# Softmax-denominator round trip (load sums, store and spread reciprocals) moved to the ACT queue for six of eight units, with a new step schedule

A Trainium2 kernel in raw Bass, reviewed for correctness before it was run.

## The reference

~~~python
import numpy as np
import jax
import jax.numpy as jnp
def _softmax(x, axis=-1):
    return jax.nn.softmax(x, axis=axis)
def _gelu(x):
    return jax.nn.gelu(x, approximate=True)
def _silu(x):
    return jax.nn.silu(x)
def _sigmoid(x):
    return jax.nn.sigmoid(x)
def _layernorm(x, axis=-1, eps=1e-05):
    m = jnp.mean(x, axis=axis, keepdims=True)
    v = jnp.var(x, axis=axis, keepdims=True)
    return (x - m) / jnp.sqrt(v + eps)
def _scatter_add(tgt, idx, src, axis=0):
    return tgt.at[idx].add(src)
def _segment_sum(src, seg, n):
    return jax.ops.segment_sum(src, seg, n)
kernel_name = 'mk_seq_preln_d1_jaxref_r4_5c7816'
def setup_inputs(seed: int=0):
    np.random.seed(seed)
    _w = jnp.asarray
    def _L0_attn_setup():
        import jax, jax.numpy as jnp
        import numpy as np
        B, S, H = (2, 512, 512)
        NH, HD = (16, H // 16)
        WINDOW = 256
        THETA = 10000.0
        EPS = 1e-06
        def rmsnorm(x, w):
            var = jnp.mean(jnp.square(x), axis=-1, keepdims=True)
            return x * jax.lax.rsqrt(var + EPS) * w
        def rope(x, cos, sin):
            d2 = x.shape[-1] // 2
            x1, x2 = (x[..., :d2], x[..., d2:])
            c = cos[None, :, None, :]
            s = sin[None, :, None, :]
            return jnp.concatenate([x1 * c - x2 * s, x2 * c + x1 * s], axis=-1)
        key = jax.random.key(seed)
        k1, k2, k3 = jax.random.split(key, 3)
        sc = 1.0 / np.sqrt(H)
        return {'hidden_states': jax.random.normal(k1, (B, S, H), dtype=jnp.float32), 'Wqkv': jax.random.normal(k2, (H, 3 * H), dtype=jnp.float32) * sc, 'q_norm_w': jnp.ones((H,), dtype=jnp.float32), 'k_norm_w': jnp.ones((H,), dtype=jnp.float32), 'Wo': jax.random.normal(k3, (H, H), dtype=jnp.float32) * sc}
    _L0_attn_in = _L0_attn_setup()
    def _L0_ffn_setup():
        import jax, jax.numpy as jnp
        import numpy as np
        def ternary_quantize(t, threshold, scale):
            return jnp.where(t > threshold, scale, jnp.where(t < -threshold, -scale, 0.0)).astype(t.dtype)
        key = jax.random.key(seed)
        k1, k2, k3 = jax.random.split(key, 3)
        B, S, D = (4, 1024, 512)
        x = jax.random.normal(k1, (B, S, D), dtype=jnp.float32)
        weight = jax.random.normal(k2, (D, D), dtype=jnp.float32) * 0.02
        rram_variation = jax.random.normal(k3, (D, D), dtype=jnp.float32) * 0.05
        return {'x': x, 'weight': weight, 'rram_variation': rram_variation}
    _L0_ffn_in = _L0_ffn_setup()
    _d = {'L0_attn_hidden_states': _L0_attn_in['hidden_states'], 'L0_attn_Wqkv': _L0_attn_in['Wqkv'], 'L0_attn_q_norm_w': _L0_attn_in['q_norm_w'], 'L0_attn_k_norm_w': _L0_attn_in['k_norm_w'], 'L0_attn_Wo': _L0_attn_in['Wo'], 'L0_ffn_weight': _L0_ffn_in['weight'], 'L0_ffn_rram_variation': _L0_ffn_in['rram_variation']}
    _x0 = _d['L0_attn_hidden_states']
    _d['L0_attn_hidden_states'] = jax.random.normal(jax.random.fold_in(jax.random.key(seed), 1), (1, 2048, 512), dtype=_x0.dtype)
    del _x0
    return _d
def reference(L0_attn_hidden_states, L0_attn_Wqkv, L0_attn_q_norm_w, L0_attn_k_norm_w, L0_attn_Wo, L0_ffn_weight, L0_ffn_rram_variation):
    def _L0_attn_ref(hidden_states, Wqkv, q_norm_w, k_norm_w, Wo):
        import jax, jax.numpy as jnp
        import numpy as np
        B, S, H = (2, 512, 512)
        NH, HD = (16, H // 16)
        WINDOW = 256
        THETA = 10000.0
        EPS = 1e-06
        def rmsnorm(x, w):
            var = jnp.mean(jnp.square(x), axis=-1, keepdims=True)
            return x * jax.lax.rsqrt(var + EPS) * w
        def rope(x, cos, sin):
            d2 = x.shape[-1] // 2
            x1, x2 = (x[..., :d2], x[..., d2:])
            c = cos[None, :, None, :]
            s = sin[None, :, None, :]
            return jnp.concatenate([x1 * c - x2 * s, x2 * c + x1 * s], axis=-1)
        b, s, h = hidden_states.shape
        qkv = hidden_states @ Wqkv
        q, k, v = jnp.split(qkv, 3, axis=-1)
        q = rmsnorm(q, q_norm_w)
        k = rmsnorm(k, k_norm_w)
        q = q.reshape(b, s, NH, HD)
        k = k.reshape(b, s, NH, HD)
        v = v.reshape(b, s, NH, HD)
        inv_freq = 1.0 / THETA ** (jnp.arange(0, HD, 2, dtype=jnp.float32) / HD)
        freqs = jnp.arange(s, dtype=jnp.float32)[:, None] * inv_freq[None, :]
        cos, sin = (jnp.cos(freqs), jnp.sin(freqs))
        q = rope(q, cos, sin)
        k = rope(k, cos, sin)
        q_idx = jnp.arange(s)[:, None]
        k_idx = jnp.arange(s)[None, :]
        mask = (q_idx >= k_idx) & (q_idx - k_idx <= WINDOW - 1)
        scale = 1.0 / np.sqrt(HD)
        scores = jnp.einsum('bqhd,bkhd->bhqk', q, k) * scale
        scores = jnp.where(mask[None, None, :, :], scores, jnp.float32(-jnp.inf))
        probs = jax.nn.softmax(scores, axis=-1)
        o = jnp.einsum('bhqk,bkhd->bqhd', probs, v).reshape(b, s, h)
        return o @ Wo
    def _L0_ffn_ref(x, weight, rram_variation):
        import jax, jax.numpy as jnp
        import numpy as np
        def ternary_quantize(t, threshold, scale):
            return jnp.where(t > threshold, scale, jnp.where(t < -threshold, -scale, 0.0)).astype(t.dtype)
        TH_X, SC_X = (0.33, 0.5)
        TH_W, SC_W = (0.2, 0.6)
        x_q = ternary_quantize(x, TH_X, SC_X)
        w_q = ternary_quantize(weight, TH_W, SC_W)
        w_rram = w_q + rram_variation
        return jnp.einsum('bsd,od->bso', x_q, w_rram)
    x = L0_attn_hidden_states
    x = x + _L0_attn_ref(_layernorm(x, axis=-1), L0_attn_Wqkv, L0_attn_q_norm_w, L0_attn_k_norm_w, L0_attn_Wo)
    x = x + _L0_ffn_ref(_layernorm(x, axis=-1), L0_ffn_weight, L0_ffn_rram_variation)
    return x
_drawn_inputs = setup_inputs
def setup_inputs(seed=0):
    import zlib
    import numpy as np
    out = dict(_drawn_inputs(seed))
    spreads = {'L0_attn_q_norm_w': (1.0, 0.2), 'L0_attn_k_norm_w': (1.0, 0.2)}
    factors = {}
    for name, (base, spread) in spreads.items():
        noise = np.random.default_rng([zlib.crc32(name.encode()), seed]).standard_normal(out[name].shape)
        drawn = base * np.exp(spread * noise) if base else spread * noise
        out[name] = jnp.asarray(drawn.astype(out[name].dtype))
    for name, factor in factors.items():
        out[name] = (out[name] * factor).astype(out[name].dtype)
    return out
~~~

## The kernel before

This version passed the check below.

Parts that the change does not touch are left out, as marked.

~~~python
from contextlib import ExitStack
import numpy as np
import concourse.bass as bass
from concourse import mybir
F32 = mybir.dt.float32
F32R = mybir.dt.float32r
BF16 = mybir.dt.bfloat16
U32 = mybir.dt.uint32
ALU = mybir.AluOpType
ACT = mybir.ActivationFunctionType
AX_X = mybir.AxisListType.X
P = 128
SEQ, DIM = 2048, 512
HEADS, HEAD_DIM = 16, 32
HALF = HEAD_DIM // 2
WINDOW = 256
TILES = SEQ // P
CHUNKS = DIM // P
GROUP = 512
GT = GROUP // P
GROUPS = SEQ // GROUP
PAIRS = TILES // 2
STEPS = HEADS * PAIRS
STACKED = 3 * HEAD_DIM
MAXROWS = 2
NSTACK = 3
ST_LAG = 10
PV_LAG = 11
NPT = 5
LN_EPS, RMS_EPS, THETA = 1e-5, 1e-6, 10000.0
SCALE = 1.0 / float(np.sqrt(HEAD_DIM))
TH_X, SC_X, TH_W, SC_W = 0.33, 0.5, 0.2, 0.6
LOWEST = -3.0e38
def build(nc, x_d, wqkv_d, qkw_d, wo_d, wf_d, rram_d, cos_d, sin_d, ident_d, out_d):
    ctx = ExitStack()
    with ctx:
        def sb(name, shape, dt=F32):
            return ctx.enter_context(nc.sbuf_tensor(name, shape, dt))
        def steps(name):
            return ctx.enter_context(nc.semaphore(name))
        sum_scr = nc.dram_tensor("sum_scr", [2, HEADS, SEQ // 2], F32, kind="Internal").ap()
        rec_scr = nc.dram_tensor("rec_scr", [2, HEADS, SEQ // 2], F32, kind="Internal").ap()
        qk_scr = nc.dram_tensor("qk_scr", [2, HEADS, 3, HEAD_DIM, SEQ], F32, kind="Internal").ap()
        zero_scr = nc.dram_tensor("zero_scr", [P - STACKED, SEQ], F32, kind="Internal").ap()
        ones_scr = nc.dram_tensor("ones_scr", [P - STACKED, SEQ], F32, kind="Internal").ap()
        region_w = sb("region_w", [P, 12288], F32R)
        wqk = region_w[:, 0:8192].rearrange("p (s k n) -> p s k n", s=2, k=CHUNKS)
        wv = region_w[:, 8192:12288].rearrange("p (s k n) -> p s k n", s=2, k=CHUNKS)
        q_stack = [region_w[:, 4096 * i:4096 * i + SEQ] for i in range(NSTACK)]
        k_stack = [region_w[:, 4096 * i + SEQ:4096 * i + 2 * SEQ] for i in range(NSTACK)]
        o_split = [region_w[:, 4096 * i:4096 * (i + 1)].rearrange("p (s c t) -> p s c t", s=2, c=CHUNKS)
                   for i in ((HEADS - 3) % NSTACK, (HEADS - 2) % NSTACK)]
# ... lines 53 to 82 left out
        v_raw = stage_w[:, :, :].rearrange("p i (a n) -> p (i a) n", a=2)
        rec_bc = sb("rec_bc", [P, SEQ])
        last_n = rec_bc[:, :].rearrange("p (i t) -> p i t", i=4)
        diag = sb("diag", [P, 2, GROUP])
        ident = sb("ident", [P, P])
# ... lines 88 to 102 left out
        w_fold = region_m[:, 4096:5120].rearrange("p (i n) -> p i n", i=2)
        sums = sb("sums", [P, 2, 32])
        recs = sb("recs", [P, 2, 32])
        psum = ctx.enter_context(nc.psum_tensor("psum", [P, 8, 512], F32))
        BANK_XT, BANK_SUMS, BANK_PAIR, BANK_RMS = 0, 1, 2, 6
        BANK_ST, BANK_O = 4, 6
        BANK_WO, BANK_XQ, BANK_FFN = 0, 7, 5
        NWO = 5
# ... lines 111 to 130 left out
        a_rows = [steps(f"a_rows{i}") for i in range(2)]
        a_stage = [steps(f"a_stage{i}") for i in range(2)]
        a_sums, a_recs, a_bc = steps("a_sums"), steps("a_recs"), steps("a_bc")
        a_wraw = [steps(f"a_wraw{i}") for i in range(2)]
        a_wraw2 = [steps(f"a_wraw2{i}") for i in range(2)]
        filled, score, merged, maxed = (steps(n) for n in ("filled", "score", "merged", "maxed"))
        m_high, m_low, m_tr, m_row = steps("m_high"), steps("m_low"), steps("m_tr"), steps("m_row")
        st, expd, selected, pv, staged = (steps(n) for n in ("st", "expd", "selected", "pv", "staged"))
        recd, o_done = steps("recd"), steps("o_done")
        wo_high, wo_low = steps("wo_high"), steps("wo_low")
        w_tern, w_tr, wf_high, wf_low = steps("w_tern"), steps("w_tr"), steps("wf_high"), steps("wf_low")
# ... lines 142 to 152 left out
        def pair_free(engine, n):
            if n < 2:
                return
            g, p = divmod(n - 2, 6)
            if p < 4:
                engine.wait_ge(roped, 4 * (4 * g + p) + 4)
                engine.wait_ge(squared, 8 * g + 2 * p + 2)
            else:
                engine.wait_ge(v_out, 4 * g + 2 * (p - 4) + 2)
        def qk_raw(p):
            if p < 2:
                return region_o[:, 1024 * p:1024 * (p + 1)].rearrange("p (k n) -> p k n", k=CHUNKS)
            return normed[:, 2 * p - 4:2 * p - 2, :].rearrange("p i (a n) -> p (i a) n", a=2)
        def w_halves(p):
            for half in range(2):
                yield (qk_raw(p).rearrange(
                           "c k (h x f) -> c x k h f", x=2, f=HALF)[:, half],
                       lambda s, half=half: wqk[:, s, :, 256 * p + P * half:256 * p + P * (half + 1)].rearrange(
                           "c k (h f) -> c k h f", f=HALF))
        def xt_bank(t):
            return (BANK_XT, BANK_RMS, BANK_RMS + 1, BANK_SUMS)[t] if t < GT else BANK_XT
        def high_buffer(n):
            return half_h[:, n % 4, :] if n < 8 * GROUPS - 4 else last_h[:, n % 4, :]
        def low_buffer(n):
            return normed[:, n % 4, :].bitcast(F32R) if n < 8 * GROUPS - 4 else last_n[:, n % 4, :].bitcast(F32R)
        def buffer_free(engine, n):
            if n < 8 * GROUPS - 4:
                if n // 4 - 1 >= 0:
                    engine.wait_ge(a_half[n % 4], 48 * (n // 4))
        def low_wait(engine, n):
            if n in LOW_DVE:
                engine.wait_ge(k_low, LOW_DVE.index(n) + 1)
            else:
                engine.wait_ge(q_low, n - sum(m < n for m in LOW_DVE) + 1)
        def half_from(h):
            return SEQ - GROUP if h == 0 else SEQ // 2
        def head_pair(n):
            return divmod(n, PAIRS)
        LOW_DVE = [8 * GROUPS - i for i in (8, 7, 4, 3)]
        M_TR = {4 * c + 5: c for c in range(2 * HEADS)}
        TERN = [36, 52, 68, 84]
        TERN_OPS = {t + 2 * i: (k, i) for k, t in enumerate(TERN) for i in range(4)}
        W_TR = {TERN[i // 2] + 8 + 6 * (i % 2): i for i in range(8)}
        STAGED = {4 * c + 5 + PV_LAG + 3 * (c == 0): c for c in range(2 * HEADS)}
        after = {2 * c + half: 32 * c + 29 + PV_LAG + 6 * half for c in range(CHUNKS) for half in range(2)}
        LOAD_SUMS = {n + 2: u for u, n in after.items()}
        RECIP = {n + 5 + 2 * (u % 2): u for u, n in after.items()}
        SPREAD = {n + 7 + 2 * (u % 2): u for u, n in after.items()}
        DIVIDE = {n + 10 + 3 * (u % 2) + 2 * q: 2 * u + q for u, n in after.items() for q in range(2)}
        EARLY_O = [STEPS - 3, STEPS + 1, STEPS + 5]
        SPLIT_O = [(0, 0), (0, 1), (0, 2), (1, 0), (1, 1), (1, 2), (0, 3), (1, 3)] + [
            (g, c) for g in (2, 3) for c in range(CHUNKS)]
        BY_DVE = (0, CHUNKS - 1)
        LATE_STORES = {6: 2, 12: 3, 18: 6, 22: 7}
        LAST = STEPS + 32
        WO_S = [16, 20, 24, 28]
        block = ctx.enter_context(nc.Block())
        @block.sync
        def _(eng):
            def load_x(g):
                for i in range(GT):
                    eng.dma_start(x_in[:, i, :], x_tiles[GT * g + i]).then_inc(a_x, 16)
            def load_wo(k):
                if k >= 2:
                    eng.wait_ge(wo_low, k - 1)
                eng.dma_start(stage_w[:, k % 2, 0:DIM], wo_d[P * k:P * (k + 1), :]).then_inc(a_wraw[k % 2], 16)
            def load_trig(g):
                cols = slice(GROUP * g, GROUP * (g + 1))
                eng.dma_start(trig[:, g % 2, 0, :], cos_d[:, cols]).then_inc(a_trig[g % 2], 16)
                eng.dma_start(trig[:, g % 2, 1, :], sin_d[:, cols]).then_inc(a_trig[g % 2], 16)
            def store_half(g, c):
                n = 8 * g + c
                qk, hg, half = c // 4, (c // 2) % 2, c % 2
                for s in range(3):
                    high = s != (1 if qk else 2)
                    if s == 0:
                        eng.wait_ge(q_high, n + 1)
                        low_wait(eng, n)
                    dst = qk_scr[qk, 8 * hg:8 * hg + 8, s, HALF * half:HALF * (half + 1),
                                 GROUP * g:GROUP * (g + 1)]
                    stored = a_half if n < 8 * GROUPS - 4 else a_last
                    eng.dma_start(dst, f32(high_buffer(n) if high else low_buffer(n))).then_inc(stored[n % 4], 16)
            load_x(0)
            eng.dma_start(ident[:, :], ident_d).then_inc(a_const, 16)
# ... lines 237 to 244 left out
            rest = P - STACKED
            eng.dma_start(zero_scr, rec_bc[0:rest, :]).then_inc(a_zero, 16)
            eng.dma_start(ones_scr[MAXROWS:rest, :], rec_bc[0:rest - MAXROWS, :]).then_inc(a_zero, 16)
            eng.wait_ge(const_set, 4)
            eng.dma_start(ones_scr[0:MAXROWS, :].rearrange("r (b t) -> (r b) t", t=P),
                                      ones[0:MAXROWS * SEQ // P, :]).then_inc(a_zero, 16)
            eng.wait_ge(xhat, GT)
            load_x(1)
# ... lines 253 to 270 left out
            def prepare_stack(i):
                eng.wait_ge(a_zero, 48)
                if i < 2:
                    eng.wait_ge(qk_mm, 8 * GROUPS)
                else:
                    eng.wait_ge(v_mm, TILES)
                eng.dma_start(f32(q_stack[i][STACKED:P, :]), zero_scr).then_inc(a_ones[i], 16)
                eng.dma_start(f32(k_stack[i][STACKED:P, :]), ones_scr).then_inc(a_ones[i], 16)
            def load_stack(h, half):
                i = h % NSTACK
                cols = slice(half_from(h), SEQ) if half else slice(0, half_from(h))
                if h >= NSTACK:
                    eng.wait_ge(st, TILES * (h - NSTACK) + TILES // 2 * (half + 1))
                    eng.dma_start(f32(q_stack[i][STACKED:STACKED + MAXROWS, cols]),
                                                        zero_scr[0:MAXROWS, cols]).then_inc(a_zeros[i][half], 16)
                for qk, stack in ((0, q_stack), (1, k_stack)):
                    eng.dma_start(f32(stack[i][0:STACKED, cols]),
                                                        qk_scr[qk, h].rearrange("s d t -> (s d) t")[:, cols]).then_inc(a_stack[i][half], 16)
            for i in range(2):
                eng.wait_ge(a_half[i], 48 * (2 * (GROUPS - 1)))
            for i in range(2):
                prepare_stack(i)
            load_stack(0, 0)
            for c in (0, 1, 4, 5):
                store_half(GROUPS - 1, c)
            for i in range(2):
                eng.wait_ge(a_half[i], 48 * (2 * GROUPS - 1))
                eng.wait_ge(a_last[i], 48)
            load_stack(0, 1)
            load_stack(1, 0)
            def load_x3(t):
                if t >= 4:
                    eng.wait_ge(x1_s, t - 3)
                eng.dma_start(x3[:, t % 4, :], x_tiles[t]).then_inc(a_x3[t % 4], 16)
            for s in range(LAST):
                if s in M_TR:
                    c = M_TR[s]
                    h, half = divmod(c, 2)
                    eng.wait_ge(m_row, c + 1)
                    dst = q_stack[h % NSTACK][STACKED:STACKED + MAXROWS, 1024 * half:1024 * (half + 1)]
                    eng.dma_start(f32(dst), f32(max_rows[:, c % 2, :])).then_inc(a_rows[c % 2], 16)
                if s == 6:
                    load_stack(1, 1)
                if s == 9:
                    prepare_stack(2)
                if s in (9, 10):
                    load_stack(2, s - 9)
                if s in LATE_STORES:
                    store_half(GROUPS - 1, LATE_STORES[s])
                if s == 30:
                    for i in range(2, 4):
                        eng.wait_ge(a_half[i], 48 * (2 * GROUPS - 1))
                        eng.wait_ge(a_last[i], 48)
                if s % PAIRS == 6 and NSTACK <= s // PAIRS + 2 < HEADS:
                    load_stack(s // PAIRS + 2, 0)
                if s % PAIRS == 2 and NSTACK <= s // PAIRS + 1 < HEADS:
                    load_stack(s // PAIRS + 1, 1)
                if s in STAGED:
                    c = STAGED[s]
                    h, half = divmod(c, 2)
                    eng.wait_ge(staged, c + 1)
                    tokens = slice(1024 * half, 1024 * (half + 1))
                    rows = HEAD_DIM * (h % 4)
                    dst = sum_scr[half, h, :].rearrange("(j e t) -> e j t", e=2, t=2 * P)
                    src = o_stage[HEAD_DIM:HEAD_DIM + 65:64, c % 2, :].rearrange("p (j t) -> p j t", t=2 * P)
                    eng.dma_start(dst, src).then_inc(a_stage[c % 2], 16)
                    for e in range(2):
                        dst = o_t[rows:rows + HEAD_DIM, h // 4, tokens].rearrange("p (j e t) -> p e j t", e=2, t=2 * P)
                        src = o_stage[64 * e:64 * e + HEAD_DIM, c % 2, :].rearrange("p (j t) -> p j t", t=2 * P)
                        eng.dma_start(dst[:, e], src).then_inc(a_stage[c % 2], 16)
                if s in SPREAD:
                    u = SPREAD[s]
                    c, half = divmod(u, 2)
                    eng.wait_ge(a_recs, 16 * (u + 1))
                    if 2 * (u - 2) + 1 >= 0:
                        eng.wait_ge(o_done, 2 * (u - 2) + 2)
                    eng.dma_start(
                        rec_bc[:, 1024 * half:1024 * (half + 1)],
                        rec_scr[half, 4 * c:4 * c + 4, :].rearrange("h (o t) -> h o t", o=1).to_broadcast(
                            [4, HEAD_DIM, SEQ // 2])).then_inc(a_bc, 16)
                if s in LOAD_SUMS:
                    u = LOAD_SUMS[s]
                    c, half = divmod(u, 2)
                    eng.wait_ge(a_stage[half], 48 * (4 * c + 4))
                    if u - 2 >= 0:
                        eng.wait_ge(recd, u - 1)
                    eng.dma_start(sums[:, u % 2, :], sum_scr[half, 4 * c:4 * c + 4, :].rearrange(
                        "h (i t) -> (h i) t", t=32)).then_inc(a_sums, 16)
                if s in RECIP:
                    u = RECIP[s]
                    c, half = divmod(u, 2)
                    eng.wait_ge(recd, u + 1)
                    eng.dma_start(rec_scr[half, 4 * c:4 * c + 4, :].rearrange("h (i t) -> (h i) t", t=32),
                                              recs[:, u % 2, :]).then_inc(a_recs, 16)
                if s in (STEPS + PV_LAG + 2, STEPS + PV_LAG + 4):
                    eng.wait_ge(expd, 2 * STEPS)
                    eng.wait_ge(selected, 2 * STEPS - HEADS)
                    eng.wait_ge(pv, STEPS // 2)
                    for t in ((0, 1) if s == STEPS + PV_LAG + 2 else (2, 3)):
                        load_x3(t)
                if s + 6 in WO_S[2:]:
                    load_wo(WO_S.index(s + 6))
                if s + 8 in TERN:
                    k = TERN.index(s + 8)
                    if k == 0:
                        eng.wait_ge(wo_low, 4)
                    if k >= 2:
                        eng.wait_ge(w_tern, 4 * (k - 2) + 4)
                    eng.dma_start(stage_w[:, k % 2, 0:DIM], wf_d[P * k:P * (k + 1), :]).then_inc(a_wraw2[k % 2], 16)
                    eng.dma_start(stage_w[:, k % 2, DIM:2 * DIM], rram_d[P * k:P * (k + 1), :]).then_inc(a_wraw2[k % 2], 16)
            for t in range(TILES):
                if t + 4 < TILES:
                    load_x3(t + 4)
                if t >= 3:
                    eng.wait_ge(out_s, t - 2)
                    eng.dma_start(out_tiles[t - 3], out_stage[:, (t - 3) % 4, :]).then_inc(a_out[(t - 3) % 4], 16)
            for t in range(TILES - 3, TILES):
                eng.wait_ge(out_s, t + 1)
                eng.dma_start(out_tiles[t], out_stage[:, t % 4, :]).then_inc(a_out[t % 4], 16)
            for i in range(4):
                eng.wait_ge(a_out[i], 16 * (TILES // 4))
        @block.tensor
        def _(eng):
            SPLIT = ((0, 0), (0, 1), (1, 0))
            def transpose_x(t):
                eng.wait_ge(xhat, t + 1)
                if t >= GT:
# ... lines 398 to 403 left out
            def project_qk(g, p):
                n = 6 * g + p
                pair_free(eng, n)
                for half in range(2):
# ... lines 408 to 410 left out
                    for k in range(CHUNKS):
                        for a, b in SPLIT:
                            w = wqk[:, a, k, 256 * p + P * half:256 * p + P * (half + 1)]
                            last = nc.tensor.matmul(psum[:, BANK_PAIR + 2 * (n % 2) + half, :], w,
                                                    x_t[g % 2][:, b, k, :], start=(k == 0 and a + b == 0),
                                                    stop=(k == CHUNKS - 1 and a == 1))
                    last.then_inc(qk_mm, 1)
            def project_v(g, p, e):
# ... lines 419 to 449 left out
            for g in range(GROUPS):
# ... lines 451 to 462 left out
                for e in range(2):
                    project_v(g, 1, e)
                    if e == (1 if g + 1 < GROUPS else 0):
                        spread_rms(g, 1)
            def scores(n):
# ... lines 468 to 478 left out
                elif n == 0:
                    eng.wait_ge(r_dev, 2 * GROUPS)
                    eng.wait_ge(xt_low, TILES)
                else:
                    eng.wait_ge(v_out, TILES - 2)
                qs, ks = q_stack[h % NSTACK], k_stack[h % NSTACK]
# ... lines 485 to 495 left out
            def transpose_w(i):
                k, d0 = divmod(i, 2)
                eng.wait_ge(w_tern, 4 * k + 4)
                return k, 2 * d0
# ... lines 500 to 520 left out
            def times_v(n, part):
                h, j = head_pair(n)
                c = n // 4
                eng.wait_ge(selected, (2 * PAIRS - 1) * h + min(2 * (j - 1 + part) + 1, 2 * PAIRS - 2) + 1)
                if n % 4 == 1 and part == 0:
                    if c - 2 >= 0:
                        eng.wait_ge(staged, c - 1)
# ... lines 528 to 531 left out
                for i in (2 * part, 2 * part + 1):
                    for lane in range(2):
# ... lines 534 to 537 left out
                        at = first + P * (q0 - 2 * (j - 1 + lane))
                        for r, w in ((2 * lane, v[:, kt, HEAD_DIM * h:HEAD_DIM * (h + 1)]),
                                     (2 * lane + 1, ones[:, 0:HEAD_DIM])):
                            last = nc.tensor.matmul(psum[32 * r:32 * r + 32, BANK_O + c % 2, at:at + P * width], w,
                                                    probs, start=start, stop=stop, tile_position=(0, 32 * r))
                if part:
                    last.then_inc(pv, 1)
            for s in range(STEPS + PV_LAG + 1):
                if 0 <= s - ST_LAG < STEPS:
                    scores_t(s - ST_LAG)
                if s < STEPS:
                    scores(s)
                else:
                    if s - 2 < STEPS:
                        eng.wait_ge(maxed, s - 1)
# ... lines 553 to 563 left out
            def project_o(t, chunks):
                g, i = divmod(t, GT)
                if chunks[0] == 0:
                    if t >= NWO:
# ... lines 568 to 573 left out
                for c in chunks:
                    n = SPLIT_O.index((g, c))
                    eng.wait_ge(o_high, n + 1)
                    if (g, c) == BY_DVE:
                        eng.wait_ge(o_low_dve, 1)
                    else:
                        eng.wait_ge(o_low, n - (n > SPLIT_O.index(BY_DVE)) + 1)
                    for a, b in SPLIT:
                        last = nc.tensor.matmul(psum[:, BANK_WO + t % NWO, :],
                                                o_split[g % 2][:, a, c, P * i:P * (i + 1)], wo[:, b, c, :],
                                                start=(c == 0 and a + b == 0), stop=(c == CHUNKS - 1 and a == 1))
                if chunks[-1] == CHUNKS - 1:
                    last.then_inc(wo_mm, 1)
# ... lines 587 to 596 left out
            def ffn(t):
# ... lines 598 to 600 left out
                if t >= 2:
                    eng.wait_ge(out_s, t - 1)
                else:
                    eng.wait_ge(expd, 2 * STEPS)
                j = 0
# ... lines 606 to 614 left out
            for t in range(TILES + 6):
                if t < TILES:
                    project_o(t, range(CHUNKS - 1 if t < NWO else 0, CHUNKS))
                if 0 <= t - 5 < TILES:
                    transpose_xq(t - 5)
# ... lines 620 to 622 left out
        def _(eng):
# ... lines 624 to 629 left out
            def high_x(t):
                eng.wait_ge(xtr, t + 1)
                g, i = divmod(t, GT)
                if g >= 2:
                    eng.wait_ge(v_mm, GT * (g - 2) + 4)
                nc.scalar.copy(x_t[g % 2][:, 0, :, P * i:P * (i + 1)],
                                            psum[:, xt_bank(t), :].rearrange("p (k t) -> p k t", k=CHUNKS)).then_inc(xt_high, 1)
            def squares(g, p):
                for half in range(2):
# ... lines 639 to 641 left out
                    if m >= 0:
                        eng.wait_ge(sq_added, (3 * (m // 2) + (0 if m % 2 == 0 else 2)) + 1)
                    nc.scalar.activation(square[:, half, :],
                                                      psum[:, BANK_PAIR + 2 * ((6 * g + p) % 2) + half, :],
# ... lines 646 to 671 left out
            for g in range(GROUPS):
                if g + 1 < GROUPS:
                    ln_sqrt(g + 1)
                for p in range(4):
# ... lines 676 to 678 left out
                    if g + 1 < GROUPS:
                        high_x(GT * (g + 1) + p)
                    if p < 2 and g:
                        high_qk(g - 1, 4 + 2 * p)
                        high_qk(g - 1, 5 + 2 * p)
                    if p < 2 and g == 0:
                        high_w(2 + p)
                    if p == 2 and g == 0:
                        eng.wait_ge(a_wv, 16)
                        for k in range(CHUNKS):
# ... lines 689 to 695 left out
                    evacuate_v(g, 1, e)
                    if g + 1 == GROUPS:
                        high_qk(g, 4 + 2 * e)
                        high_qk(g, 5 + 2 * e)
            nc.scalar.activation(exp_ready[:, :], ln_bias[:, 0:1], ACT.Exp)
            def exponentials(n):
                h, j = head_pair(n)
                if (n - NPT + 1) // 2 >= 0:
                    eng.wait_ge(pv, (n - NPT + 1) // 2 + 1)
                if n == 0:
                    eng.wait_ge(xtr, TILES)
                    eng.wait_ge(roped, 16 * GROUPS)
                for e in range(2):
                    eng.wait_ge(st, 2 * n + e + 1)
                    cols = P * min(3, TILES - 2 * j - e)
                    nc.scalar.activation(prob[:, n % NPT, e, 0:cols], psum[:, BANK_ST + e, 0:cols],
                                                   ACT.Exp, scale=SCALE).then_inc(expd, 1)
            def stage(c):
                eng.wait_ge(pv, 2 * c + 2)
                if c >= 2:
                    eng.wait_ge(a_stage[c % 2], 48 * (c // 2))
                if c == 0:
                    for i in range(2, 4):
                        eng.wait_ge(a_half[i], 48 * (2 * GROUPS - 1))
                nc.scalar.copy(o_stage[:, c % 2, :], psum[:, BANK_O + c % 2, :]).then_inc(staged, 1)
            def high_o(g, chunks):
                for c in chunks:
                    eng.wait_ge(o_done, GROUPS * c + g + 1)
                    if g < 2 and c == 0:
                        eng.wait_ge(st, TILES * (HEADS - 2 + g))
                    if g >= 2:
                        eng.wait_ge(wo_mm, GT * (g - 2) + 4)
                    nc.scalar.copy(o_split[g % 2][:, 0, c, :], o_t[:, c, GROUP * g:GROUP * (g + 1)]).then_inc(o_high, 1)
            for s in range(STEPS + PV_LAG + 3):
                at_end = s >= STEPS
                if s in STAGED and at_end:
                    stage(STAGED[s])
                if 0 <= s - ST_LAG < STEPS:
                    exponentials(s - ST_LAG)
                if s in STAGED and not at_end:
                    stage(STAGED[s])
                if s in EARLY_O:
                    high_o(0, [EARLY_O.index(s)])
                if s in WO_S:
                    k = WO_S.index(s)
                    eng.wait_ge(a_wraw[k % 2], 16 * (k // 2 + 1))
                    eng.wait_ge(a_last[k], 48)
                    nc.scalar.copy(wo[:, 0, k, :], stage_w[:, k % 2, 0:DIM]).then_inc(wo_high, 1)
            high_o(1, range(CHUNKS - 1))
            high_o(0, [CHUNKS - 1])
            high_o(1, [CHUNKS - 1])
            copies = {u + 3 if u < 5 else u + 5: u for u in range(TILES)}
            splits = {1: (2, range(CHUNKS - 1)), 5: (2, [CHUNKS - 1]), 8: (3, range(CHUNKS))}
            for t in range(TILES + 5):
                if t in copies:
                    u = copies[t]
                    eng.wait_ge(xq_tr, u + 1)
                    if u - 2 >= 0:
                        eng.wait_ge(ffn_mm, u - 1)
                    nc.scalar.copy(
                        xq_t[u % 2][:, :, :],
                        psum[:, BANK_XQ, 0:DIM // 2].bitcast(BF16).rearrange("p (c t) -> p c t", c=CHUNKS)).then_inc(xq_out, 1)
                if t in splits:
                    high_o(*splits[t])
                if t < TILES:
                    eng.wait_ge(aggr3, t + 1)
                    if t - 4 >= 0:
                        eng.wait_ge(rstd3, t - 3)
                    nc.scalar.activation(dev[:, t % 4:t % 4 + 1], mean_var[:, t % 4, 1:2], ACT.Sqrt,
                                                   bias=ln_bias[:, 0:1]).then_inc(dev3, 1)
        @block.gpsimd
        def _(eng):
            nc.gpsimd.memset(ones[:, :], 1.0).then_inc(const_set, 1)
            nc.gpsimd.memset(ln_bias[:, 0:1], LN_EPS).then_inc(const_set, 1)
            nc.gpsimd.memset(ln_bias[:, 1:2], RMS_EPS).then_inc(const_set, 1)
            nc.gpsimd.memset(mask[:, :, :], 1.0).then_inc(const_set, 1)
            nc.gpsimd.memset(rec_bc[:, :], 0.0).then_inc(zero_set, 1)
            eng.wait_ge(const_set, 4)
            nc.gpsimd.affine_select(out=mask[:, :, :], in_=mask[:, :, :], compare_op=ALU.is_ge,
# ... lines 775 to 785 left out
            def add_squares(g, p):
                s = p // 2
                eng.wait_ge(squared, 8 * g + 2 * p + 2)
                if p % 2 == 0:
                    if g:
                        eng.wait_ge(sq_mm, 2 * (g - 1) + s + 1)
                    nc.gpsimd.tensor_tensor(sqsum[:, s, :], square[:, 0, :], square[:, 1, :], ALU.add).then_inc(sq_added, 1)
                else:
                    for half in range(2):
                        n = 6 * g + 3 * s + 1 + half
# ... lines 796 to 798 left out
            def low_qk(g, c):
                n = 8 * g + c
                if n not in LOW_DVE:
                    eng.wait_ge(q_high, n + 1)
                    nc.gpsimd.tensor_tensor(low_buffer(n), f32(low_buffer(n)), f32(high_buffer(n)),
                                                       ALU.subtract).then_inc(q_low, 1)
            for g in range(GROUPS):
                for p in range(4):
                    add_squares(g, p)
                    rotate(g, p)
                    if p < 2 and g:
                        low_qk(g - 1, 4 + 2 * p)
                        low_qk(g - 1, 5 + 2 * p)
# ... lines 812 to 832 left out
            for g, c in SPLIT_O[CHUNKS - 1:]:
                if (g, c) == BY_DVE:
                    continue
                if (g, c) == (2, CHUNKS - 1):
                    eng.wait_ge(a_bc, 16 * (2 * CHUNKS))
                    for i in (2, 3):
                        eng.wait_ge(o_done, GROUPS * CHUNKS - 5 + i + 1)
                        cols = slice(GROUP * i, GROUP * (i + 1))
                        nc.gpsimd.tensor_tensor(o_t[:, CHUNKS - 1, cols], o_t[:, CHUNKS - 1, cols],
                                                            rec_bc[:, cols], ALU.mult).then_inc(o_done, 1)
                low_o(g, c)
        @block.vector
        def _(eng):
# ... lines 846 to 858 left out
            def normalise(t):
                g, i = divmod(t, GT)
                eng.wait_ge(ln_rstd, g + 1)
                if t - 2 >= 0:
# ... lines 863 to 865 left out
            def low_x(t):
                g, i = divmod(t, GT)
                eng.wait_ge(xt_high, t + 1)
                vec.tensor_tensor(x_t[g % 2][:, 1, :, P * i:P * (i + 1)],
# ... lines 870 to 921 left out
            for g in range(GROUPS):
# ... lines 923 to 929 left out
                for p in range(4):
                    rope_products(g, p)
                    if more:
                        low_x(t + p)
                        if p < 2:
                            normalise(t + 2 + p)
                    if p < 2 and g:
                        scale_qk(g - 1, 4 + 2 * p)
                        scale_qk(g - 1, 5 + 2 * p)
                    if p < 2 and g == 0:
                        low_w(2 + p)
                    if p == 2 and g == 0:
                        for k in range(CHUNKS):
                            eng.wait_ge(wv_high, k + 1)
# ... lines 944 to 947 left out
                for c in range(4):
                    scale_qk(g, c)
                if not more:
                    low_qk(LOW_DVE[:2])
                rms_recip(g, 1)
            def fill(h):
                if h == 0:
                    eng.wait_ge(r_dev, 2 * GROUPS)
                else:
                    eng.wait_ge(maxed, PAIRS * h - 1)
                vec.memset(psum[:, 0:2, 0:P], LOWEST).then_inc(filled, 1)
# ... lines 959 to 966 left out
            def maximum(n):
# ... lines 968 to 972 left out
                if j == 0:
                    vec.tensor_reduce(neg_max[:, h % 2, 0:1], psum[:, slot, 0:P], axis=AX_X, op=ALU.max, negate=True)
                    vec.tensor_reduce(neg_max[:, h % 2, 1:2], psum[:, slot + 1, 0:2 * P], axis=AX_X,
                                                 op=ALU.max, negate=True).then_inc(maxed, 1)
                else:
                    vec.tensor_reduce(neg_max[:, h % 2, 2 * j:2 * j + 2], psum[:, slot:slot + 2, 0:2 * P],
                                                 axis=AX_X, op=ALU.max, negate=True).then_inc(maxed, 1)
            def split_maxima(c):
                h, half = divmod(c, 2)
                eng.wait_ge(maxed, 4 * c + 4)
                if c >= 2:
# ... lines 984 to 994 left out
            def ternary_w(k, i):
# ... lines 996 to 1006 left out
                elif i == 2:
                    vec.tensor_tensor(fold, fold, w, ALU.subtract).then_inc(w_tern, 1)
                else:
                    vec.tensor_tensor(fold, fold, var, ALU.add).then_inc(w_tern, 1)
            def split_wf(i, s):
# ... lines 1012 to 1020 left out
            def recip_sums(u):
                eng.wait_ge(a_sums, 16 * (u + 1))
                if u - 2 >= 0:
                    eng.wait_ge(a_recs, 16 * (u - 1))
                vec.reciprocal(recs[:, u % 2, :], sums[:, u % 2, :]).then_inc(recd, 1)
            def divide(i):
                c, g = divmod(i, GROUPS)
                cols = slice(GROUP * g, GROUP * (g + 1))
                eng.wait_ge(a_bc, 16 * (i // 2 + 1))
                vec.tensor_tensor(o_t[:, c, cols], o_t[:, c, cols], rec_bc[:, cols], ALU.mult).then_inc(o_done, 1)
            def finish_projections(s):
                for c in ((4, 5), (6, 7))[s]:
# ... lines 1033 to 1039 left out
            for s in range(LAST):
# ... lines 1041 to 1046 left out
                if s < STEPS:
                    maximum(s)
                    if s % PAIRS == PAIRS - 2 and s // PAIRS + 1 < HEADS:
                        fill(s // PAIRS + 1)
                    if s % 4 == 3:
# ... lines 1052 to 1057 left out
                if s in TERN_OPS:
                    ternary_w(*TERN_OPS[s])
                if s in RECIP:
                    recip_sums(RECIP[s])
                if s in DIVIDE and DIVIDE[s] < late:
                    divide(DIVIDE[s])
                    if DIVIDE[s] == late - 1:
                        eng.wait_ge(o_high, SPLIT_O.index(BY_DVE) + 1)
                        vec.tensor_tensor(o_split[0][:, 1, CHUNKS - 1, :], o_t[:, CHUNKS - 1, 0:GROUP],
# ... lines 1067 to 1110 left out
def kernel(L0_attn_hidden_states, L0_attn_Wqkv, L0_attn_q_norm_w, L0_attn_k_norm_w, L0_attn_Wo, L0_ffn_weight,
# ... lines 1112 to 1114 left out
    f4 = np.float32
    inv_freq = (f4(1.0) / np.power(f4(THETA), np.arange(0, HEAD_DIM, 2, dtype=f4) / f4(HEAD_DIM))).astype(f4)
    angle = (np.arange(SEQ, dtype=f4)[None, :] * inv_freq[:, None]).astype(f4).astype(np.float64)
    cos = np.tile(np.cos(angle).astype(f4), (P // HALF, 1))
    sin = np.tile(np.sin(angle).astype(f4), (P // HALF, 1))
    def by_chunk(w):
        return np.asarray(w).reshape(2, 8, 2, HALF).transpose(1, 3, 0, 2).reshape(P, CHUNKS)
    arrays = {
        "x": np.ascontiguousarray(np.asarray(L0_attn_hidden_states).reshape(SEQ, DIM)),
        "wqkv": np.ascontiguousarray(L0_attn_Wqkv),
        "qkw": np.ascontiguousarray(np.concatenate([by_chunk(L0_attn_q_norm_w), by_chunk(L0_attn_k_norm_w)], 1)),
# ... lines 1126 to 1131 left out
    args = [nc.dram_tensor(f"in_{n}", a.shape, mybir.dt.from_np(a.dtype), kind="ExternalInput").ap()
            for n, a in arrays.items()]
    out = nc.dram_tensor("out", (SEQ, DIM), F32, kind="ExternalOutput").ap()
# ... lines 1135 to 1138 left out
~~~

## The change

The row sums of the softmax go through DRAM to be repacked, inverted on the Vector engine, stored and broadcast into `rec_bc`, so that `o_t` can be divided. The change issues these three DMAs from the Scalar engine for units 0 to 5 (`BY_ACT`), so that SP's stack loads and stage stores no longer queue behind their waits. The last two units stay on SP with their old timing. The steps of the load, reciprocal, store, spread and divide are spaced out afresh for the moved units, so that each engine should find its data ready.

~~~diff
--- before.py
+++ after.py
@@ -194,12 +194,15 @@
         TERN_OPS = {t + 2 * i: (k, i) for k, t in enumerate(TERN) for i in range(4)}
         W_TR = {TERN[i // 2] + 8 + 6 * (i % 2): i for i in range(8)}
         STAGED = {4 * c + 5 + PV_LAG + 3 * (c == 0): c for c in range(2 * HEADS)}
         after = {2 * c + half: 32 * c + 29 + PV_LAG + 6 * half for c in range(CHUNKS) for half in range(2)}
-        LOAD_SUMS = {n + 2: u for u, n in after.items()}
-        RECIP = {n + 5 + 2 * (u % 2): u for u, n in after.items()}
-        SPREAD = {n + 7 + 2 * (u % 2): u for u, n in after.items()}
-        DIVIDE = {n + 10 + 3 * (u % 2) + 2 * q: 2 * u + q for u, n in after.items() for q in range(2)}
+        BY_ACT = range(2 * CHUNKS - 2)
+        LOAD_SUMS = {n + (3 if u in BY_ACT else 2): u for u, n in after.items()}
+        RECIP = {n + (6 if u in BY_ACT else 5 + 2 * (u % 2)): u for u, n in after.items()}
+        STORE_RECS = {n + (8 if u in BY_ACT else 5 + 2 * (u % 2)): u for u, n in after.items()}
+        SPREAD = {n + (10 if u in BY_ACT else 7 + 2 * (u % 2)): u for u, n in after.items()}
+        DIVIDE = {n + (14 if u in BY_ACT else 10 + 3 * (u % 2)) + 2 * q: 2 * u + q
+                  for u, n in after.items() for q in range(2)}
         EARLY_O = [STEPS - 3, STEPS + 1, STEPS + 5]
         SPLIT_O = [(0, 0), (0, 1), (0, 2), (1, 0), (1, 1), (1, 2), (0, 3), (1, 3)] + [
             (g, c) for g in (2, 3) for c in range(CHUNKS)]
         BY_DVE = (0, CHUNKS - 1)
@@ -301,8 +304,29 @@
             def load_x3(t):
                 if t >= 4:
                     eng.wait_ge(x1_s, t - 3)
                 eng.dma_start(x3[:, t % 4, :], x_tiles[t]).then_inc(a_x3[t % 4], 16)
+            def load_sums(u):
+                c, half = divmod(u, 2)
+                eng.wait_ge(a_stage[half], 48 * (4 * c + 4))
+                if u - 2 >= 0:
+                    eng.wait_ge(recd, u - 1)
+                eng.dma_start(sums[:, u % 2, :], sum_scr[half, 4 * c:4 * c + 4, :].rearrange(
+                    "h (i t) -> (h i) t", t=32)).then_inc(a_sums, 16)
+            def store_recs(u):
+                c, half = divmod(u, 2)
+                eng.wait_ge(recd, u + 1)
+                eng.dma_start(rec_scr[half, 4 * c:4 * c + 4, :].rearrange("h (i t) -> (h i) t", t=32),
+                              recs[:, u % 2, :]).then_inc(a_recs, 16)
+            def spread_recs(u):
+                c, half = divmod(u, 2)
+                eng.wait_ge(a_recs, 16 * (u + 1))
+                if u >= 2:
+                    eng.wait_ge(o_done, 2 * (u - 2) + 2)
+                eng.dma_start(
+                    rec_bc[:, 1024 * half:1024 * (half + 1)],
+                    rec_scr[half, 4 * c:4 * c + 4, :].rearrange("h (o t) -> h o t", o=1).to_broadcast(
+                        [4, HEAD_DIM, SEQ // 2])).then_inc(a_bc, 16)
             for s in range(LAST):
                 if s in M_TR:
                     c = M_TR[s]
                     h, half = divmod(c, 2)
@@ -337,32 +361,14 @@
                     for e in range(2):
                         dst = o_t[rows:rows + HEAD_DIM, h // 4, tokens].rearrange("p (j e t) -> p e j t", e=2, t=2 * P)
                         src = o_stage[64 * e:64 * e + HEAD_DIM, c % 2, :].rearrange("p (j t) -> p j t", t=2 * P)
                         eng.dma_start(dst[:, e], src).then_inc(a_stage[c % 2], 16)
-                if s in SPREAD:
-                    u = SPREAD[s]
-                    c, half = divmod(u, 2)
-                    eng.wait_ge(a_recs, 16 * (u + 1))
-                    if 2 * (u - 2) + 1 >= 0:
-                        eng.wait_ge(o_done, 2 * (u - 2) + 2)
-                    eng.dma_start(
-                        rec_bc[:, 1024 * half:1024 * (half + 1)],
-                        rec_scr[half, 4 * c:4 * c + 4, :].rearrange("h (o t) -> h o t", o=1).to_broadcast(
-                            [4, HEAD_DIM, SEQ // 2])).then_inc(a_bc, 16)
-                if s in LOAD_SUMS:
-                    u = LOAD_SUMS[s]
-                    c, half = divmod(u, 2)
-                    eng.wait_ge(a_stage[half], 48 * (4 * c + 4))
-                    if u - 2 >= 0:
-                        eng.wait_ge(recd, u - 1)
-                    eng.dma_start(sums[:, u % 2, :], sum_scr[half, 4 * c:4 * c + 4, :].rearrange(
-                        "h (i t) -> (h i) t", t=32)).then_inc(a_sums, 16)
-                if s in RECIP:
-                    u = RECIP[s]
-                    c, half = divmod(u, 2)
-                    eng.wait_ge(recd, u + 1)
-                    eng.dma_start(rec_scr[half, 4 * c:4 * c + 4, :].rearrange("h (i t) -> (h i) t", t=32),
-                                              recs[:, u % 2, :]).then_inc(a_recs, 16)
+                if s in SPREAD and SPREAD[s] not in BY_ACT:
+                    spread_recs(SPREAD[s])
+                if s in LOAD_SUMS and LOAD_SUMS[s] not in BY_ACT:
+                    load_sums(LOAD_SUMS[s])
+                if s in STORE_RECS and STORE_RECS[s] not in BY_ACT:
+                    store_recs(STORE_RECS[s])
                 if s in (STEPS + PV_LAG + 2, STEPS + PV_LAG + 4):
                     eng.wait_ge(expd, 2 * STEPS)
                     eng.wait_ge(selected, 2 * STEPS - HEADS)
                     eng.wait_ge(pv, STEPS // 2)
@@ -725,16 +731,43 @@
                         eng.wait_ge(st, TILES * (HEADS - 2 + g))
                     if g >= 2:
                         eng.wait_ge(wo_mm, GT * (g - 2) + 4)
                     nc.scalar.copy(o_split[g % 2][:, 0, c, :], o_t[:, c, GROUP * g:GROUP * (g + 1)]).then_inc(o_high, 1)
+            def load_sums(u):
+                c, half = divmod(u, 2)
+                eng.wait_ge(a_stage[half], 48 * (4 * c + 4))
+                if u - 2 >= 0:
+                    eng.wait_ge(recd, u - 1)
+                eng.dma_start(sums[:, u % 2, :], sum_scr[half, 4 * c:4 * c + 4, :].rearrange(
+                    "h (i t) -> (h i) t", t=32)).then_inc(a_sums, 16)
+            def store_recs(u):
+                c, half = divmod(u, 2)
+                eng.wait_ge(recd, u + 1)
+                eng.dma_start(rec_scr[half, 4 * c:4 * c + 4, :].rearrange("h (i t) -> (h i) t", t=32),
+                              recs[:, u % 2, :]).then_inc(a_recs, 16)
+            def spread_recs(u):
+                c, half = divmod(u, 2)
+                eng.wait_ge(a_recs, 16 * (u + 1))
+                if u >= 2:
+                    eng.wait_ge(o_done, 2 * (u - 2) + 2)
+                eng.dma_start(
+                    rec_bc[:, 1024 * half:1024 * (half + 1)],
+                    rec_scr[half, 4 * c:4 * c + 4, :].rearrange("h (o t) -> h o t", o=1).to_broadcast(
+                        [4, HEAD_DIM, SEQ // 2])).then_inc(a_bc, 16)
             for s in range(STEPS + PV_LAG + 3):
                 at_end = s >= STEPS
                 if s in STAGED and at_end:
                     stage(STAGED[s])
                 if 0 <= s - ST_LAG < STEPS:
                     exponentials(s - ST_LAG)
                 if s in STAGED and not at_end:
                     stage(STAGED[s])
+                if s in LOAD_SUMS and LOAD_SUMS[s] in BY_ACT:
+                    load_sums(LOAD_SUMS[s])
+                if s in STORE_RECS and STORE_RECS[s] in BY_ACT:
+                    store_recs(STORE_RECS[s])
+                if s in SPREAD and SPREAD[s] in BY_ACT:
+                    spread_recs(SPREAD[s])
                 if s in EARLY_O:
                     high_o(0, [EARLY_O.index(s)])
                 if s in WO_S:
                     k = WO_S.index(s)
~~~

## The check

The check is the build for the chip, then a run in the instruction-level simulator with its race detector on. The run must end, and the outputs must be finite and agree with the reference within bounds. The ways it can end:

A. it passes
B. a data race: two accesses to the same memory (SBUF, PSUM or DRAM) that nothing orders, a PSUM bank conflict among them
C. a semaphore race: a wait that different increments can meet, or an increment or clear that is not ordered with a wait and can change what the wait sees
D. deadlock or hang: instructions wait on each other for ever, whether the build finds the cycle, the simulator stops, or the run times out
E. NaN or inf turns up in an output or on the way
F. wrong values: finite, but they differ from the reference by more than the check allows
G. a read of memory that was never written or still holds another tile's data, or an access out of bounds
H. the build refuses the kernel: no space, an operand or instruction that the hardware rules do not allow, or a check of the builder such as low-precision accumulation
I. the chip stops the program with an error

## The review, before the run

**Schedule in numbers.** `after` gives n = 40, 46, 72, 78, 104, 110, 136, 142.

| Step for u = 0 to 5 | Values |
|---|---|
| load | 43, 49, 75, 81, 107, 113 |
| reciprocal | 46, 52, 78, 84, 110, 116 |
| store | 48, 54, 80, 86, 112, 118 |
| spread | 50, 56, 82, 88, 114, 120 |
| divides | 54/56, 60/62, 86/88, 92/94, 118/120, 124/126 |

No dict keys collide. ACT's loop ends at 141, so all six units are issued. Units 6 and 7 keep their old steps.

**Buffers.**
- `sums`: `load_sums` waits `recd >= u-1`, so the reciprocal of u-2 has read the slot. Safe.
- `recs`: `recip_sums` waits `a_recs >= 16*(u-1)`. Safe.
- `rec_bc` halves: `eng.wait_ge(o_done, 2 * (u - 2) + 2)` covers both divides of u-2. Safe.
- `last_n` aliases `rec_bc`. SP used to wait `a_last` before spreading. ACT waits `a_last[k]` for k = 0..3 at steps 16 to 28, before its first spread at 50. Safe.
- `sum_scr` and `o_t` are covered by ACT's own wait on `a_stage[half]`. The next increment of that semaphore needs a later `stage` on ACT: step 48 after 43, and step 52 after 49. Safe.
- `rec_scr` slices are written once each, and the spread waits for the store.

**Deadlock.** ACT at n+3 needs SP's stage stores at step 32c+40 or 32c+44, which need ACT only up to those steps. The store at n+8 needs DVE step n+6, and the divide at n+14 needs ACT step n+10. No cycle found.

**`a_sums`.** The load of u+1 follows `store_recs(u)` on ACT (48 before 49, 80 before 81). That store waits `recd >= u+1`, so the reciprocal's wait has already passed. SP's load of u = 6 follows `staged >= 31`, which ACT signals at 136, after its spread at 120. Safe across the two queues.

**`a_recs`.** `spread_recs(u)` waits for store u before the store of u+1 is issued. One wait is looser than before: `recip_sums(3)` at 84 waits for 32 while store 2 may be in flight, and in the same way `recip_sums(5)` at 116 waits for 64 while store 4 may be in flight. ACT had already seen 32 at step 56 and 64 at step 88, so only store 1 can meet the first and only store 3 the second.

**`a_bc`: the place that deserves least trust.** This is one semaphore for all spreads. `divide(0)` and `divide(1)` wait `a_bc >= 16`, meaning spread 0. placeholder

Before the change, `RECIP` for u = 1 was step 53, after the divides of u = 0 at 50 and 52. `recd >= 2` gated store 1, and through it spread 1. DVE program order therefore put spread 1 after both waits.

Now the reciprocal of u = 1 is at 52 and the divides of u = 0 are at 54 and 56. The chain to spread 1 is recip(1), `recd` = 2, store 1, `a_recs` = 32, spread 1. It passes no divide of u = 0.

The `o_done` wait is skipped for u < 2. For u = 3 it asks for 4, which covers `divide(3)` but not `divide(4)`.

ACT's other work before spread 1 does not supply the order:
- `exponentials(46)` needs `scores_t(46)`, which follows `scores(55)` on the Tensor engine.
- By the visible tail `eng.wait_ge(maxed, s - 1)`, that reaches only `maximum(53)`, in DVE step 53.
- `stage(10)` needs `pv >= 22`, which is earlier still.

Equal step numbers on two engines do not synchronise them. Nothing on ACT waits for spread 0 to land before issuing spread 1.

The Trainium skill's page "DMA: Bandwidth & Descriptors" says that issue order does not give completion order, and that two DMAs in flight on one semaphore can fill each other's count. Increments of spread 1 can thus help meet `a_bc >= 16`. The pattern repeats for u = 3 (reciprocal 84, divides 86/88) and u = 5 (116, 118/120). Likely timing gives right numbers, but a detector that follows ordering should object to the increment against the wait.

**Numerics and shapes.** The DMA patterns are the same as before. Sharing these semaphores between the ACT and SP queues is ordered through `staged`.

Chances: A 22, B 7, C 64, D 3, E 0.5, F 1, G 0.5, H 1.5, I 0.5.

Forecast: C

## The result

The version failed with a semaphore race.

~~~text
SemaphoreRace: Activation (I-5071) increments semaphore 172:a_bc from 16 to 32 and is not ordered after DVE (I-7300)'s wait for it >= 16, which can be met by Activation (I-5031) (incremented it to 16) and also by this update: on hardware the wait may pass after either.
~~~

## The repair

A later version passed the same check. Against the failing version:

~~~diff
--- before.py
+++ after.py
@@ -124,19 +124,21 @@
         qk_mm, v_mm, v_out = steps("qk_mm"), steps("v_mm"), steps("v_out")
         roped, squared, rotated, sq_added = steps("roped"), steps("squared"), steps("rotated"), steps("sq_added")
         sq_mm, r_dev, r_rec, diag_s, rms_mm = (steps(n) for n in ("sq_mm", "r_dev", "r_rec", "diag_s", "rms_mm"))
         scaled, q_high, q_low, k_low = steps("scaled"), steps("q_high"), steps("q_low"), steps("k_low")
         a_stack = [[steps(f"a_stack{i}{half}") for half in range(2)] for i in range(NSTACK)]
         a_ones = [steps(f"a_ones{i}") for i in range(NSTACK)]
         a_zeros = [[steps(f"a_zeros{i}{half}") for half in range(2)] for i in range(NSTACK)]
         a_rows = [steps(f"a_rows{i}") for i in range(2)]
         a_stage = [steps(f"a_stage{i}") for i in range(2)]
-        a_sums, a_recs, a_bc = steps("a_sums"), steps("a_recs"), steps("a_bc")
+        a_sums = [steps(f"a_sums{i}") for i in range(2)]
+        a_recs = [steps(f"a_recs{i}") for i in range(2)]
+        a_bc = [steps(f"a_bc{i}") for i in range(2)]
         a_wraw = [steps(f"a_wraw{i}") for i in range(2)]
         a_wraw2 = [steps(f"a_wraw2{i}") for i in range(2)]
         filled, score, merged, maxed = (steps(n) for n in ("filled", "score", "merged", "maxed"))
         m_high, m_low, m_tr, m_row = steps("m_high"), steps("m_low"), steps("m_tr"), steps("m_row")
         st, expd, selected, pv, staged = (steps(n) for n in ("st", "expd", "selected", "pv", "staged"))
         recd, o_done = steps("recd"), steps("o_done")
         wo_high, wo_low = steps("wo_high"), steps("wo_low")
         w_tern, w_tr, wf_high, wf_low = steps("w_tern"), steps("w_tr"), steps("wf_high"), steps("wf_low")
         a_x3 = [steps(f"a_x3{i}") for i in range(4)]
@@ -305,33 +307,33 @@
                 if t >= 4:
                     eng.wait_ge(x1_s, t - 3)
                 eng.dma_start(x3[:, t % 4, :], x_tiles[t]).then_inc(a_x3[t % 4], 16)
             def load_sums(u):
                 c, half = divmod(u, 2)
                 eng.wait_ge(a_stage[half], 48 * (4 * c + 4))
                 if u - 2 >= 0:
                     eng.wait_ge(recd, u - 1)
                 eng.dma_start(sums[:, u % 2, :], sum_scr[half, 4 * c:4 * c + 4, :].rearrange(
-                    "h (i t) -> (h i) t", t=32)).then_inc(a_sums, 16)
+                    "h (i t) -> (h i) t", t=32)).then_inc(a_sums[u % 2], 16)
             def store_recs(u):
                 c, half = divmod(u, 2)
                 eng.wait_ge(recd, u + 1)
                 eng.dma_start(rec_scr[half, 4 * c:4 * c + 4, :].rearrange("h (i t) -> (h i) t", t=32),
-                              recs[:, u % 2, :]).then_inc(a_recs, 16)
+                              recs[:, u % 2, :]).then_inc(a_recs[u % 2], 16)
             def spread_recs(u):
                 c, half = divmod(u, 2)
-                eng.wait_ge(a_recs, 16 * (u + 1))
+                eng.wait_ge(a_recs[u % 2], 16 * (u // 2 + 1))
                 if u >= 2:
                     eng.wait_ge(o_done, 2 * (u - 2) + 2)
                 eng.dma_start(
                     rec_bc[:, 1024 * half:1024 * (half + 1)],
                     rec_scr[half, 4 * c:4 * c + 4, :].rearrange("h (o t) -> h o t", o=1).to_broadcast(
-                        [4, HEAD_DIM, SEQ // 2])).then_inc(a_bc, 16)
+                        [4, HEAD_DIM, SEQ // 2])).then_inc(a_bc[u % 2], 16)
             for s in range(LAST):
                 if s in M_TR:
                     c = M_TR[s]
                     h, half = divmod(c, 2)
                     eng.wait_ge(m_row, c + 1)
                     dst = q_stack[h % NSTACK][STACKED:STACKED + MAXROWS, 1024 * half:1024 * (half + 1)]
                     eng.dma_start(f32(dst), f32(max_rows[:, c % 2, :])).then_inc(a_rows[c % 2], 16)
                 if s == 6:
                     load_stack(1, 1)
@@ -732,33 +734,33 @@
                     if g >= 2:
                         eng.wait_ge(wo_mm, GT * (g - 2) + 4)
                     nc.scalar.copy(o_split[g % 2][:, 0, c, :], o_t[:, c, GROUP * g:GROUP * (g + 1)]).then_inc(o_high, 1)
             def load_sums(u):
                 c, half = divmod(u, 2)
                 eng.wait_ge(a_stage[half], 48 * (4 * c + 4))
                 if u - 2 >= 0:
                     eng.wait_ge(recd, u - 1)
                 eng.dma_start(sums[:, u % 2, :], sum_scr[half, 4 * c:4 * c + 4, :].rearrange(
-                    "h (i t) -> (h i) t", t=32)).then_inc(a_sums, 16)
+                    "h (i t) -> (h i) t", t=32)).then_inc(a_sums[u % 2], 16)
             def store_recs(u):
                 c, half = divmod(u, 2)
                 eng.wait_ge(recd, u + 1)
                 eng.dma_start(rec_scr[half, 4 * c:4 * c + 4, :].rearrange("h (i t) -> (h i) t", t=32),
-                              recs[:, u % 2, :]).then_inc(a_recs, 16)
+                              recs[:, u % 2, :]).then_inc(a_recs[u % 2], 16)
             def spread_recs(u):
                 c, half = divmod(u, 2)
-                eng.wait_ge(a_recs, 16 * (u + 1))
+                eng.wait_ge(a_recs[u % 2], 16 * (u // 2 + 1))
                 if u >= 2:
                     eng.wait_ge(o_done, 2 * (u - 2) + 2)
                 eng.dma_start(
                     rec_bc[:, 1024 * half:1024 * (half + 1)],
                     rec_scr[half, 4 * c:4 * c + 4, :].rearrange("h (o t) -> h o t", o=1).to_broadcast(
-                        [4, HEAD_DIM, SEQ // 2])).then_inc(a_bc, 16)
+                        [4, HEAD_DIM, SEQ // 2])).then_inc(a_bc[u % 2], 16)
             for s in range(STEPS + PV_LAG + 3):
                 at_end = s >= STEPS
                 if s in STAGED and at_end:
                     stage(STAGED[s])
                 if 0 <= s - ST_LAG < STEPS:
                     exponentials(s - ST_LAG)
                 if s in STAGED and not at_end:
                     stage(STAGED[s])
                 if s in LOAD_SUMS and LOAD_SUMS[s] in BY_ACT:
@@ -861,19 +863,20 @@
                 if j < PAIRS - 1:
                     far = prob[:, n % NPT, :, 2 * P:3 * P]
                     nc.gpsimd.affine_select(out=far, in_=far, compare_op=ALU.is_ge, fill=0.0,
                                                           base=WINDOW - 1 - 2 * P, pattern=[[0, 2], [-1, P]],
                                                           channel_multiplier=1).then_inc(selected, 1)
             for g, c in SPLIT_O[CHUNKS - 1:]:
                 if (g, c) == BY_DVE:
                     continue
                 if (g, c) == (2, CHUNKS - 1):
-                    eng.wait_ge(a_bc, 16 * (2 * CHUNKS))
+                    for half in range(2):
+                        eng.wait_ge(a_bc[half], 16 * CHUNKS)
                     for i in (2, 3):
                         eng.wait_ge(o_done, GROUPS * CHUNKS - 5 + i + 1)
                         cols = slice(GROUP * i, GROUP * (i + 1))
                         nc.gpsimd.tensor_tensor(o_t[:, CHUNKS - 1, cols], o_t[:, CHUNKS - 1, cols],
                                                             rec_bc[:, cols], ALU.mult).then_inc(o_done, 1)
                 low_o(g, c)
         @block.vector
         def _(eng):
             vec = nc.vector
@@ -1046,26 +1049,26 @@
                 eng.wait_ge(w_tr, i + 1)
                 for e in range(2):
                     src = psum[:, 2 * (s % 2) + e, 3 * P:4 * P]
                     high = wf[:, 0, d0 + e, P * k:P * (k + 1)]
                     vec.tensor_scalar(high, src, SC_X, None, ALU.mult).then_inc(wf_high, 1)
                     eng.wait_ge(wf_high, 2 * i + e + 1)
                     vec.scalar_tensor_tensor(wf[:, 1, d0 + e, P * k:P * (k + 1)], src, SC_X, f32(high),
                                                          ALU.mult, ALU.subtract).then_inc(wf_low, 1)
             def recip_sums(u):
-                eng.wait_ge(a_sums, 16 * (u + 1))
+                eng.wait_ge(a_sums[u % 2], 16 * (u // 2 + 1))
                 if u - 2 >= 0:
-                    eng.wait_ge(a_recs, 16 * (u - 1))
+                    eng.wait_ge(a_recs[u % 2], 16 * (u // 2))
                 vec.reciprocal(recs[:, u % 2, :], sums[:, u % 2, :]).then_inc(recd, 1)
             def divide(i):
                 c, g = divmod(i, GROUPS)
                 cols = slice(GROUP * g, GROUP * (g + 1))
-                eng.wait_ge(a_bc, 16 * (i // 2 + 1))
+                eng.wait_ge(a_bc[i // 2 % 2], 16 * (i // 4 + 1))
                 vec.tensor_tensor(o_t[:, c, cols], o_t[:, c, cols], rec_bc[:, cols], ALU.mult).then_inc(o_done, 1)
             def finish_projections(s):
                 for c in ((4, 5), (6, 7))[s]:
                     scale_qk(GROUPS - 1, c)
                 if s == 0:
                     low_qk(LOW_DVE[2:])
             late = GROUPS * CHUNKS - 2
             eng.wait_ge(mask_set, 1)
             fill(0)
~~~

## Why

**The fault.** All eight broadcasts into `rec_bc` increment one semaphore, `a_bc`, by 16. `divide` accepts a running total: `eng.wait_ge(a_bc, 16 * (i // 2 + 1))`. `divide(0)` and `divide(1)` both wait for 16, which is meant to mean that spread 0 has landed. This holds only if spread 1 cannot be in flight until those waits have passed or spread 0 is known to have landed.

**What ordered them before.** `after` gives n = 40 for unit 0 and n = 46 for unit 1.

| Event | Step before | Step after |
|---|---|---|
| the two divides of unit 0 (DVE) | 50, 52 | 54, 56 |
| reciprocal of unit 1 (DVE) | 53 | 52 |
| store of unit 1 | 53 on SP | 54 on ACT |
| spread of unit 1 | 55 on SP | 56 on ACT |

Spread 1 waits for `a_recs`, which waits for store 1. Store 1 waits for `recd >= 2`, which comes from the reciprocal of unit 1.

In the passing version that reciprocal stood after both divides of unit 0 in DVE program order, so the chain carried their waits with it. In the failing version it stands before them. The chain reaches spread 1 without passing either wait.

The lines at fault are the new `RECIP` and `DIVIDE` offsets. Within a pair, the odd reciprocal now falls at 6 + 6 = 12 steps past the even n, and the even divides at 14 and 16. The old values were 13 against 10 and 12. The guard in `spread_recs`, `if u >= 2:` with `o_done`, protects the reuse of a `rec_bc` half. It asks nothing of unit u-1.

**The message.** "incremented it to 16" is spread 0, and "from 16 to 32" is spread 1. Only the two divides of unit 0 wait for 16, so the DVE wait is one of theirs. Which of the two is not settled. The same arithmetic applies to units 3 and 5, but the run names only this pair.

**The repair.** These lines remove the fault:
- the new list `a_bc`, one semaphore per parity;
- `.then_inc(a_bc[u % 2], 16)` in both copies of `spread_recs`;
- `eng.wait_ge(a_bc[i // 2 % 2], 16 * (i // 4 + 1))` in `divide`.

Spread 1 now raises `a_bc[1]`, so it cannot meet a wait on `a_bc[0]`. The next increment of `a_bc[0]` is spread 2. It first waits for `o_done >= 2`, which comes after both divides of unit 0. The guard that already protected the buffer now protects the semaphore too, and the same holds for each later unit of a parity.

This is a cure. A count of 16 on `a_bc[0]` can come only from spread 0. The GpSimd wait had to follow: four spreads per parity make `16 * CHUNKS` on each.

Splitting `a_sums` and `a_recs` has nothing to do with the reported race. For `a_sums`, ACT passes `recd >= u + 1` in `store_recs(u)` before it loads the sums of unit u+1. For `a_recs`, `spread_recs(u)` waits for the full count before the next store is issued. The passing version had both orders on SP.

**Not settled.** It is not shown whether the checker would have gone on to object to anything else. Whether splitting `a_bc` alone passes, or whether the old offsets on the ACT queue pass, is not run.

## On a chip

It could do harm, though the window looks small, because spread 1 is issued only after store 1 has completed. The skill's DMA page says that the up to 16 engines of a DMA finish independently and that two DMAs in flight on one semaphore can fill each other's count, so a slow spread 0 could let `divide` multiply by `rec_bc` bytes that have not landed. This rests on that page and on the code; no chip run is shown.

## The review in hindsight

The forecast was right, and for the right reason. The deciding step was to put the old and new DVE order side by side and then follow the chain: "recip(1), `recd` = 2, store 1, `a_recs` = 32, spread 1. It passes no divide of u = 0." The review then checked that `o_done` and ACT's other work supply no substitute, and it singled out `a_bc` among three semaphores of the same form.

One remark concerned another wait: "One wait is looser than before: `recip_sums(3)` at 84 waits for 32 while store 2 may be in flight." In the passing version store 2 stood at SP step 77 and `recip_sums(3)` at DVE step 85, behind the divides of unit 2 at 82 and 84, which wait for a spread issued after store 2 had landed. There too a spread had already seen 32 before store 2 was issued. It did not affect the outcome.

## What to carry to other kernels

When a schedule of steps is retimed, recompute for every shared DMA semaphore whether each wait on a running total still precedes the issue of the next increment, or that increment's issuer has already waited for this total. Program order on the waiting engine may have been the only thing that ensured it. A guard on buffer reuse at distance two does not protect a semaphore that counts at distance one. Consider one semaphore per in-flight slot, and check that the reuse guard before the slot's next increment comes after every wait on that slot's count.
